# Two-layer edge-gated graph network with edge softmax, batch norm and layer norms

A Trainium2 kernel in raw Bass, and a series of changes to it. Each change is traced through the code, then its result is given.

The index layout (120 transposed columns, two per chunk) fixes 60 edge chunks of 500 edges, 30000 nodes and 50 node chunks of 600 rows. Each edge pass gathers source and destination rows by indirect DMA into three slots, transposes them on TensorE, and runs prefix scans on VectorE (an online softmax in layer 0, a gated sum in layer 1); the rows are then transposed back and the last row of each destination is scattered to DRAM. Node passes with five slots do the batch norm, ELU and residual into `node_table`, and after the second edge pass two layer norms. One `arena` is carved into overlapping views for successive phases, and PSUM banks are reused in pairs. Every engine runs its own stream, and counting semaphores order one engine or DMA against another.

## The inputs

The reference program's inputs, by name, type and shape:

~~~text
x: float32 [30000, 128]
src: int32 [30000]
dst: int32 [30000]
node_vec1: float32 [30000, 1]
L0_gnn_W_fc: float32 [128, 128]
L0_gnn_gamma: float32 [128]
L0_gnn_beta: float32 [128]
L1_gnn_W1: float32 [256, 128]
L1_gnn_b1: float32 [128]
L1_gnn_W2: float32 [128, 1]
L1_gnn_b2: float32 [1]
L1_gnn_gamma: float32 [128]
L1_gnn_beta: float32 [128]
~~~

## The kernel

This version passes the check below.

~~~python
from contextlib import ExitStack
import concourse.bass as bass
from concourse import mybir
F32 = mybir.dt.float32
BF16 = mybir.dt.bfloat16
I32 = mybir.dt.int32
ALU = mybir.AluOpType
ACT = mybir.ActivationFunctionType
P = 128
EPS = 1e-5
N_CONSTS = 12
BN_STEPS = 7
BANK_PAIR = [0, 2, 4, 6, 2]
ACT_NORM_FROM = 3
BIG = 1.6e38
PEELED = 2
ROWS = 125
TPC = 4
CHUNK = ROWS * TPC
ESLOTS = 3
NPART = 120
TPN = 5
NSLOTS = 5
def later(k, n):
    return not isinstance(k, int) or k >= n
def pipeline(eng, count, slots, *stages):
    def step(k, u, i):
        for lag, fn in stages:
            if later(k, lag) and (not isinstance(k, int) or k - lag < count):
                fn(k - lag, (u - lag) % slots, i + (u - lag) // slots)
    for k in range(PEELED * slots):
        step(k, k % slots, k // slots)
    with eng.Fori(PEELED, count // slots) as i:
        for u in range(slots):
            step(i * slots + u, u, i)
    for k in range(count, count + max(lag for lag, _ in stages)):
        step(k, k % slots, k // slots)
def loads_done(i):
    return 16 * (i + 1)
def gnn_two_layers(nc, x, src, dst, snorm, w_fc, gamma0, beta0, w1, b1, w2, b2, gamma1, beta1, out):
    N, D = x.shape
    E = src.shape[0]
    assert N == E and D == P and E % (CHUNK * ESLOTS) == 0
    EC = E // CHUNK
    ET = E // ROWS
    PER_PART = N // NPART
    NCH = PER_PART // TPN
    EROWS = E // NPART
    HALVES = EROWS // ROWS
    assert HALVES == 2 and NCH % NSLOTS == 0 and PER_PART * NPART == N
    keep_dram = nc.dram_tensor("keep_scratch", (E,), BF16, kind="Internal").ap()
    gate_dram = nc.dram_tensor("gate_scratch", (E,), BF16, kind="Internal").ap()
    hout_dram = nc.dram_tensor("hout_scratch", (N, D), F32, kind="Internal").ap()
    x1_dram = nc.dram_tensor("x1_scratch", (N, D), F32, kind="Internal").ap()
    agg_dram = nc.dram_tensor("agg_scratch", (N, D), F32, kind="Internal").ap()
    def node_chunk(table, c):
        return table.rearrange("(p j) f -> p j f", p=NPART)[:, bass.ds(c * TPN, TPN), :]
    with ExitStack() as ctx:
        def sb(name, shape, dt=F32):
            return ctx.enter_context(nc.sbuf_tensor(name, shape, dt))
        def sem(name):
            return ctx.enter_context(nc.semaphore(name))
        def sems(name, n):
            return [sem(f"{name}{i}") for i in range(n)]
        psum = ctx.enter_context(nc.psum_tensor("psum", [P, 8 * 512], F32))
        banks = [psum[:, 512 * i:512 * (i + 1)] for i in range(8)]
        CW = TPN * D
        node_table = sb("node_table", [P, NCH * CW])
        def node_cols(c):
            return node_table[:, bass.ds(c * CW, TPN * NPART)]
        def node_rows(c):
            return node_table[0:NPART, bass.ds(c * CW, CW)].rearrange("p (j f) -> p j f", f=D)
        def node_row(c, j):
            return node_table[0:NPART, bass.ds(c * CW + j * D, D)]
        ARENA = 16400
        arena = sb("arena", [P, ARENA])
        def carve(sizes):
            at, views = 0, []
            for n in sizes:
                views.append(arena[:, at:at + n])
                at += n
            assert at <= ARENA, at
            return views
        SRC, DST, END = range(3)
        idx_all = sb("idx_all", [P, EC + ESLOTS, 3, TPC], I32)
        idx_now = sb("idx_now", [P, ESLOTS, 3, TPC], I32)
        ident = sb("ident", [P, P])
        w_fc_sb = sb("w_fc_sb", [P, P])
        w_fcT = sb("w_fcT", [P, P])
        w1_sb = sb("w1_sb", [P, 2, P])
        w2_col = sb("w2_col", [P, 1])
        w2_wide = sb("w2_wide", [P, P])
        cols = sb("cols", [P, 16])
        b1_col, b2_col, g0_col, be0_col = (cols[:, i:i + 1] for i in range(4))
        eps_col, sd_col, rs_col, a_col, ma_col, b_col, na_col, nb_col = (cols[:, i:i + 1] for i in range(4, 12))
        mv0 = cols[:, 12:14]
        g1_row = sb("g1_row", [NPART, D])
        be1_row = sb("be1_row", [NPART, D])
        snorm_sb = sb("snorm_sb", [NPART, PER_PART])
        A = carve([EROWS] * 9)
        src_i, dst_i, nxt_i, prv_i = (a[0:NPART].bitcast(I32) for a in A[0:4])
        src_f, dst_f, same_f, end_f = (a[0:NPART] for a in A[4:8])
        bf = A[8][0:NPART].bitcast(BF16)
        keep_b, gate_b = bf[:, 0:EROWS], bf[:, EROWS:2 * EROWS]
        ZER = max(TPN, TPC) * D
        V = carve([TPC * D] * 9 + [CHUNK] * 5 + [CHUNK + 1] * 3 + [CHUNK] * 9 + [CHUNK // 2] * 3 + [ZER])
        rows_s = [v.rearrange("p (t f) -> p t f", f=D) for v in V[0:3]]
        rows_d = [v.rearrange("p (t f) -> p t f", f=D) for v in V[3:6]]
        rows_y = [v.rearrange("p (t f) -> p t f", f=D) for v in V[6:9]]
        xsT, xdT, zsT, e_t, delta = V[9:14]
        gmax = V[14:17]
        c_t, ex_t = V[17:19]
        den, num, y_t = V[19:22], V[22:25], V[25]
        hid, att_w = V[12], V[13]
        msg = V[17]
        aggT = V[19:22]
        gate_t = [v.bitcast(BF16) for v in V[26:29]]
        zeros = V[29]
        NV = carve([TPN * D] * (4 * NSLOTS) + [PER_PART * 6] + [PER_PART] * 6)
        relu_c, exp_c = ([v[:, 0:TPN * NPART] for v in NV[NSLOTS * i:NSLOTS * (i + 1)]] for i in (1, 2))
        nview = [v[0:NPART].rearrange("p (j f) -> p j f", f=D) for v in NV[0:4 * NSLOTS]]
        nx, nv, ne, no = (nview[NSLOTS * i:NSLOTS * (i + 1)] for i in range(4))
        st1 = NV[20][0:NPART].rearrange("p (j s) -> p j s", s=6)
        m_s, m_d, v_s, v_q, rstd1, mb1 = (v[0:NPART] for v in NV[21:27])
        st0 = sb("st0", [P, 2 * NCH, 6])
        st3 = sb("st3", [NPART, NSLOTS, TPN, 6])
        st2 = sb("st2", [NPART, NSLOTS, TPN, 6])
        mvA, mvB = (sb(n, [NPART, NSLOTS, TPN, 2]) for n in ("mvA", "mvB"))
        rsA, mbA, rsB, mbB = (sb(n, [NPART, NSLOTS, TPN]) for n in ("rsA", "mbA", "rsB", "mbB"))
        eps_n = sb("eps_n", [NPART, 1])
        consts = sem("consts")
        minus_one = sem("minus_one")
        shifted = sem("shifted")
        ident_zero = sem("ident_zero")
        ident_ready = sem("ident_ready")
        small = sem("small")
        tables = sem("tables")
        idx_turned = sem("idx_turned")
        idx_ready = sem("idx_ready")
        gates_stored = sem("gates_stored")
        zeros_ready = sem("zeros_ready")
        hout_zeroed = sem("hout_zeroed")
        agg_zeroed = sem("agg_zeroed")
        block = ctx.enter_context(nc.Block())
        def edge_sems(n):
            return dict(
                gathered=sems(f"gathered{n}_", ESLOTS), gates=sems(f"gates{n}_", ESLOTS),
                scattered=sems(f"scattered{n}_", ESLOTS), staged=sem(f"staged{n}"),
                turned=sem(f"turned{n}"), copied=sem(f"copied{n}"), product=sem(f"product{n}"),
                zs_copied=sem(f"zs_copied{n}"), weight=sem(f"weight{n}"), y_turned=sem(f"y_turned{n}"),
                y_rows=sem(f"y_rows{n}"), y_ready=sem(f"y_ready{n}"), logit=sem(f"logit{n}"))
        L0, L1 = edge_sems(0), edge_sems(1)
        e_ready, carry_ready, gmax_ready, delta_ready = (sem(s) for s in ("e_ready", "carry_ready", "gmax_ready", "delta_ready"))
        act_step, exps_ready, w_ready, den_ready, num_ready = (sem(s) for s in ("act_step", "exps_ready", "w_ready", "den_ready", "num_ready"))
        rec_ready, ln_small = sem("rec_ready"), sem("ln_small")
        msg_ready = sem("msg_ready")
        hout_loaded = sems("hout_loaded", NSLOTS)
        kept = sem("kept")
        scaled, node_turned, stats0 = sem("scaled"), sem("node_turned"), sem("stats0")
        bn_step, bn_sqrt = sem("bn_step"), sem("bn_sqrt")
        x_loaded = sems("x_loaded", NSLOTS)
        neg_ready, pos_ready, exp_ready, elu_ready, elu_turned, s_ready = (
            sem(s) for s in ("neg_ready", "pos_ready", "exp_ready", "elu_ready", "elu_turned", "s_ready"))
        stats1, ln_step, ln_sqrt, norm_dve, norm_act = (sem(s) for s in ("stats1", "ln_step", "ln_sqrt", "norm_dve", "norm_act"))
        x1_stored = sem("x1_stored")
        agg_loaded = sems("agg_loaded", NSLOTS)
        out_stored = sems("out_stored", NSLOTS)
        n2 = {s: sem("n2_" + s) for s in ("att", "xb", "t", "s", "stA", "mvA", "sdA", "rsA", "mbA", "normA", "stB", "mvB", "sdB", "rsB", "mbB", "normB")}
        @block.sync
        def _(sp):
            col = lambda v: v.rearrange("(p o) -> p o", o=1)
            loads = [(src_i, src.rearrange("(p j) -> p j", p=NPART)),
                     (dst_i, dst.rearrange("(p j) -> p j", p=NPART)),
                     (w_fc_sb[:, :], w_fc), (w1_sb[:, :, :], w1.rearrange("(a k) h -> k a h", a=2)),
                     (w2_col[:, :], w2), (b1_col, col(b1)), (b2_col, b2.partition_broadcast(P)),
                     (g0_col, col(gamma0)), (be0_col, col(beta0)),
                     (g1_row[:, :], gamma1.partition_broadcast(NPART)),
                     (be1_row[:, :], beta1.partition_broadcast(NPART)),
                     (snorm_sb[:, :], snorm.rearrange("(p j) o -> p (j o)", p=NPART))]
            assert len(loads) == N_CONSTS
            for to, fr in loads:
                sp.dma_start(to, fr).then_inc(consts, 16)
            sp.wait_ge(minus_one, 1)
            last = (NPART - 1) * EROWS
            sp.dma_start(nxt_i[0:NPART - 1, :], dst[1:last + 1].rearrange("(p j) -> p j", j=EROWS)).then_inc(shifted, 16)
            sp.dma_start(nxt_i[NPART - 1:NPART, 0:EROWS - 1], dst[last + 1:E].rearrange("(p j) -> p j", p=1)).then_inc(shifted, 16)
            sp.dma_start(prv_i[0:1, 1:EROWS], dst[0:EROWS - 1].rearrange("(p j) -> p j", p=1)).then_inc(shifted, 16)
            sp.dma_start(prv_i[1:NPART, :], dst[EROWS - 1:E - 1].rearrange("(p j) -> p j", j=EROWS)).then_inc(shifted, 16)
            sp.wait_ge(tables, 6)
            sp.dma_start(keep_dram.rearrange("(p j) -> p j", p=NPART), keep_b).then_inc(gates_stored, 16)
            sp.dma_start(gate_dram.rearrange("(p j) -> p j", p=NPART), gate_b).then_inc(gates_stored, 16)
            sp.wait_ge(gates_stored, 32)
            sp.wait_ge(zeros_ready, 1)
            def gate_load(L, table, used, zero=None):
                def step(k, u, i):
                    if later(k, ESLOTS):
                        sp.wait_ge(used, k - ESLOTS + 1)
                    sp.dma_start(gate_t[u][:, 0:CHUNK], table[bass.ds(k * CHUNK, CHUNK)].partition_broadcast(P)).then_inc(L["gates"][u], 16)
                    if zero is not None:
                        sp.dma_start(zero[bass.ds(k * CHUNK, CHUNK), :].rearrange("(p t) f -> p t f", t=TPN),
                                     zeros[0:CHUNK // TPN, 0:CW].rearrange("p (t f) -> p t f", f=D)).then_inc(agg_zeroed, 16)
                return step
            pipeline(sp, EC, ESLOTS, (0, gate_load(L0, gate_dram, gmax_ready, agg_dram)))
            for u in range(ESLOTS):
                sp.wait_ge(L0["scattered"][u], 16 * TPC * (EC // ESLOTS))
            def hout_load(c, u, i):
                if later(c, NSLOTS):
                    sp.wait_ge(scaled, c - NSLOTS + 1)
                sp.dma_start(nx[u], node_chunk(hout_dram, c)).then_inc(hout_loaded[u], 16)
            pipeline(sp, NCH, NSLOTS, (0, hout_load))
            def x_load(c, u, i):
                if later(c, NSLOTS):
                    sp.wait_ge(s_ready, c - NSLOTS + 1)
                sp.dma_start(nx[u], node_chunk(x, c)).then_inc(x_loaded[u], 16)
            sp.wait_ge(scaled, NCH)
            pipeline(sp, NCH, NSLOTS, (0, x_load))
            with sp.Fori(0, NCH) as c:
                sp.wait_ge(norm_dve, c + 1)
                sp.wait_ge(norm_act, c + 1)
                sp.dma_start(node_chunk(x1_dram, c), node_rows(c)).then_inc(x1_stored, 16)
            pipeline(sp, EC, ESLOTS, (0, gate_load(L1, keep_dram, L1["y_ready"])))
            for u in range(ESLOTS):
                sp.wait_ge(L1["scattered"][u], 16 * TPC * (EC // ESLOTS))
            def agg_load(c, u, i):
                if later(c, NSLOTS):
                    sp.wait_ge(n2["normA"], c - NSLOTS + 1)
                sp.dma_start(nx[u], node_chunk(agg_dram, c)).then_inc(agg_loaded[u], 16)
            def out_store(c, u, i):
                sp.wait_ge(n2["normB"], c + 1)
                sp.dma_start(node_chunk(out, c), no[u]).then_inc(out_stored[u], 16)
            pipeline(sp, NCH, NSLOTS, (0, agg_load), (4, out_store))
            for u in range(NSLOTS):
                sp.wait_ge(out_stored[u], 16 * (NCH // NSLOTS))
        @block.gpsimd
        def _(pool):
            pool.memset(nxt_i, -1)
            pool.memset(prv_i, -1).then_inc(minus_one, 1)
            pool.memset(zeros, 0.0).then_inc(zeros_ready, 1)
            pool.memset(ident[:, :], 0.0).then_inc(ident_zero, 1)
            pool.wait_ge(ident_zero, 1)
            pool.affine_select(out=ident[:, :], in_=ident[:, :], compare_op=ALU.not_equal, fill=1.0, base=0,
                               pattern=[[-1, P]], channel_multiplier=1).then_inc(ident_ready, 1)
            def gather(L, table, k, u, i):
                if later(k, ESLOTS):
                    pool.wait_ge(L["turned"], k - ESLOTS + 1)
                    pool.nop(nofuse=True)
                if later(k, 2 * ESLOTS):
                    pool.wait_ge(L["scattered"][u], (i - 1) * 16 * TPC)
                pool.tensor_copy(idx_now[0:ROWS, u, :, :],
                                 idx_all[0:ROWS, bass.ds(k, 1), :, :].rearrange("r o n t -> r (o n) t")).then_inc(L["staged"], 1)
                pool.wait_ge(L["staged"], k + 1)
                pool.nop(nofuse=True)
                for t in range(TPC):
                    for n, rows in ((SRC, rows_s), (DST, rows_d)):
                        pool.indirect_dma_start(
                            out=rows[u][0:ROWS, t, :], out_offset=None, in_=table,
                            in_offset=bass.IndirectOffsetOnAxis(ap=idx_now[0:ROWS, u, n, t:t + 1], axis=0),
                        ).then_inc(L["gathered"][u], 16)
            def scatter(L, table, k, u):
                pool.wait_ge(L["y_rows"], k + 1)
                pool.nop(nofuse=True)
                for t in range(TPC):
                    pool.indirect_dma_start(
                        out=table, out_offset=bass.IndirectOffsetOnAxis(ap=idx_now[0:ROWS, u, END, t:t + 1], axis=0),
                        in_=rows_y[u][0:ROWS, t, :], in_offset=None, bounds_check=N - 1, oob_is_err=False,
                    ).then_inc(L["scattered"][u], 16)
            def edge_pass(L, table, result, zeroed, chunks):
                for k in range(PEELED * ESLOTS):
                    gather(L, table, k, k % ESLOTS, k // ESLOTS)
                    if k == ESLOTS:
                        pool.wait_ge(zeroed, 16 * chunks)
                    if k >= ESLOTS:
                        scatter(L, result, k - ESLOTS, k % ESLOTS)
                with pool.Fori(PEELED, EC // ESLOTS) as i:
                    for u in range(ESLOTS):
                        gather(L, table, i * ESLOTS + u, u, i)
                        scatter(L, result, i * ESLOTS + u - ESLOTS, u)
                for u in range(ESLOTS):
                    pool.wait_ge(L["scattered"][u], (EC // ESLOTS - 1) * 16 * TPC)
                    pool.tensor_copy(idx_now[0:ROWS, u, END, :], idx_all[0:ROWS, EC + u, END, :]).then_inc(L["staged"], 1)
                    pool.wait_ge(L["staged"], EC + u + 1)
                    scatter(L, result, EC - ESLOTS + u, u)
            pool.wait_ge(idx_ready, 3)
            pool.wait_ge(gates_stored, 32)
            edge_pass(L0, x, hout_dram, hout_zeroed, NCH)
            pool.wait_ge(x1_stored, 16 * NCH)
            edge_pass(L1, x1_dram, agg_dram, agg_zeroed, EC)
            def add_rows(c, u, i):
                pool.wait_ge(agg_loaded[u], loads_done(i))
                pool.nop(nofuse=True)
                pool.tensor_tensor(nx[u], nx[u], node_rows(c), ALU.add).then_inc(n2["att"], 1)
                if later(c, NSLOTS):
                    pool.wait_ge(n2["mvB"], c - NSLOTS + 1)
                    pool.nop(nofuse=True)
                pool.tensor_tensor(ne[u], node_rows(c), be1_row[:, :].unsqueeze(1).to_broadcast([NPART, TPN, D]), ALU.add).then_inc(n2["xb"], 1)
            pipeline(pool, NCH, NSLOTS, (0, add_rows))
        @block.tensor
        def _(pe):
            pe.wait_ge(ident_ready, 1)
            pe.wait_ge(consts, 16 * N_CONSTS)
            pe.wait_ge(tables, 3)
            for n, tab in enumerate((src_f, dst_f, end_f)):
                for h in range(HALVES):
                    mm = pe.transpose(banks[n][0:ROWS, h * NPART:(h + 1) * NPART],
                                      tab[:, h * ROWS:(h + 1) * ROWS], ident[0:NPART, 0:NPART])
                mm.then_inc(idx_turned, 1)
            pe.transpose(banks[3][:, 0:P], w_fc_sb[:, :], ident[:, :]).then_inc(idx_turned, 1)
            def turn(L, k, u, i):
                pe.wait_ge(L["gathered"][u], (i + 1) * 32 * TPC)
                if later(k, 1):
                    pe.wait_ge(L["copied"], k)
                for bank, rows in ((0, rows_s), (1, rows_d)):
                    for t in range(TPC):
                        mm = pe.transpose(banks[bank][:, t * ROWS:(t + 1) * ROWS], rows[u][0:ROWS, t, :], ident[0:ROWS, 0:ROWS])
                mm.then_inc(L["turned"], 1)
            def turn_back(L, k, ys):
                pe.wait_ge(L["y_ready"], k + 1)
                if later(k, 1):
                    pe.wait_ge(L["y_rows"], k)
                for t in range(TPC):
                    mm = pe.transpose(banks[4][0:ROWS, t * D:(t + 1) * D], ys[:, t * ROWS:(t + 1) * ROWS], ident[:, :])
                mm.then_inc(L["y_turned"], 1)
            def step0(k, u, i):
                turn(L0, k, u, i)
                pe.wait_ge(L0["copied"], k + 1)
                if later(k, 1):
                    pe.wait_ge(L0["zs_copied"], k)
                    pe.wait_ge(e_ready, k)
                pe.matmul(banks[2][:, 0:CHUNK], w_fcT[:, :], xsT, start=True, stop=True)
                pe.matmul(banks[3][:, 0:CHUNK], w_fcT[:, :], xdT, start=True, stop=True).then_inc(L0["product"], 1)
                if later(k, 1):
                    turn_back(L0, k - 1, y_t)
            pe.wait_ge(idx_ready, 4)
            pipeline(pe, EC, ESLOTS, (0, step0))
            turn_back(L0, EC - 1, y_t)
            def turn_nodes(c, u, i):
                pe.wait_ge(scaled, c + 1)
                if later(c, 2):
                    pe.wait_ge(kept, c - 1)
                pair = BANK_PAIR[u]
                for j in range(TPN):
                    mm = pe.transpose(banks[pair + j // 3][:, (j % 3) * NPART:(j % 3 + 1) * NPART],
                                      nv[u][:, j, :], ident[0:NPART, 0:NPART])
                mm.then_inc(node_turned, 1)
            pe.wait_ge(L0["y_rows"], EC)
            pipeline(pe, NCH, NSLOTS, (0, turn_nodes))
            def turn_elu(c, u, i):
                pe.wait_ge(elu_ready, c + 1)
                if later(c, 2):
                    pe.wait_ge(s_ready, c - 1)
                pair = BANK_PAIR[u]
                for j in range(TPN):
                    mm = pe.transpose(psum[0:NPART, pair * 512 + j * D:pair * 512 + (j + 1) * D],
                                      relu_c[u][:, j * NPART:(j + 1) * NPART], ident[:, :])
                mm.then_inc(elu_turned, 1)
            pipeline(pe, NCH, NSLOTS, (0, turn_elu))
            def step1(k, u, i):
                turn(L1, k, u, i)
                pe.wait_ge(L1["copied"], k + 1)
                if later(k, 1):
                    pe.wait_ge(L1["zs_copied"], k)
                pe.matmul(banks[2][:, 0:CHUNK], w1_sb[:, 0, :], xsT, start=True, stop=False)
                pe.matmul(banks[2][:, 0:CHUNK], w1_sb[:, 1, :], xdT, start=False, stop=True).then_inc(L1["product"], 1)
                if later(k, 1):
                    turn_back(L1, k - 1, aggT[(u - 1) % ESLOTS])
                pe.wait_ge(L1["zs_copied"], k + 1)
                if later(k, 1):
                    pe.wait_ge(L1["weight"], k)
                pe.matmul(banks[3][:, 0:CHUNK], w2_wide[:, :], hid, start=True, stop=True).then_inc(L1["logit"], 1)
            pe.wait_ge(s_ready, NCH)
            pipeline(pe, EC, ESLOTS, (0, step1))
            turn_back(L1, EC - 1, aggT[(EC - 1) % ESLOTS])
        @block.scalar
        def _(act):
            act.wait_ge(zeros_ready, 1)
            with act.Fori(0, NCH) as c:
                act.dma_start(node_chunk(hout_dram, c), zeros[0:NPART, 0:CW].rearrange("p (j f) -> p j f", f=D)).then_inc(hout_zeroed, 16)
            def copy_in(L, k, free, lag):
                act.wait_ge(L["turned"], k + 1)
                if later(k, lag):
                    act.wait_ge(free, k + 1 - lag)
                act.copy(xsT, banks[0][:, 0:CHUNK])
                act.copy(xdT, banks[1][:, 0:CHUNK]).then_inc(L["copied"], 1)
            def copy_rows(L, k, u, i):
                act.wait_ge(L["y_turned"], k + 1)
                if later(k, ESLOTS):
                    act.wait_ge(L["scattered"][u], i * 16 * TPC)
                act.copy(rows_y[u][0:ROWS], banks[4][0:ROWS, :].rearrange("p (t f) -> p t f", f=D)).then_inc(L["y_rows"], 1)
            def step0(k, u, i):
                copy_in(L0, k, L0["product"], 1)
                act.wait_ge(L0["product"], k + 1)
                if later(k, 1):
                    act.wait_ge(w_ready, k)
                act.copy(zsT, banks[2][:, 0:CHUNK]).then_inc(L0["zs_copied"], 1)
                if later(k, 1):
                    copy_rows(L0, k - 1, (u - 1) % ESLOTS, i if u else i - 1)
                act.wait_ge(delta_ready, k + 1)
                if later(k, 1):
                    act.wait_ge(num_ready, k)
                act.activation(c_t, delta, ACT.Relu).then_inc(act_step, 1)
                act.activation(ex_t, delta, ACT.Relu, scale=-1.0).then_inc(act_step, 1)
                act.wait_ge(act_step, 2 * k + 2)
                act.activation(c_t, c_t, ACT.Exp, scale=-1.0)
                act.activation(ex_t, ex_t, ACT.Exp, scale=-1.0).then_inc(exps_ready, 1)
            pipeline(act, EC, ESLOTS, (0, step0))
            copy_rows(L0, EC - 1, (EC - 1) % ESLOTS, EC // ESLOTS - 1)
            def keep_cols(c, u, i):
                act.wait_ge(node_turned, c + 1)
                pair = BANK_PAIR[u]
                act.copy(node_table[:, bass.ds(c * CW, 3 * NPART)], banks[pair][:, 0:3 * NPART])
                act.copy(node_table[:, bass.ds(c * CW + 3 * NPART, 2 * NPART)], banks[pair + 1][:, 0:2 * NPART]).then_inc(kept, 1)
            pipeline(act, NCH, NSLOTS, (0, keep_cols))
            act.wait_ge(bn_step, 1)
            act.activation(sd_col, mv0[:, 1:2], ACT.Sqrt, bias=eps_col).then_inc(bn_sqrt, 1)
            act.wait_ge(bn_step, BN_STEPS)
            def elu(c, u, i):
                if later(c, NSLOTS):
                    act.wait_ge(elu_turned, c - NSLOTS + 1)
                act.activation(exp_c[u], node_cols(c), ACT.Relu, scale=na_col, bias=nb_col).then_inc(neg_ready, 1)
                act.activation(relu_c[u], node_cols(c), ACT.Relu, scale=a_col, bias=b_col).then_inc(pos_ready, 1)
                act.wait_ge(neg_ready, c + 1)
                act.activation(exp_c[u], exp_c[u], ACT.Exp, scale=-1.0).then_inc(exp_ready, 1)
            pipeline(act, NCH, NSLOTS, (0, elu))
            act.wait_ge(ln_step, 3)
            act.activation(v_s, v_q, ACT.Sqrt, bias=eps_n[:, :]).then_inc(ln_sqrt, 1)
            act.wait_ge(ln_step, 5)
            with act.Fori(0, NCH) as c:
                for j in range(ACT_NORM_FROM, TPN):
                    row = node_row(c, j)
                    a = act.activation(row, row, ACT.Identity, bias=mb1[:, bass.ds(c * TPN + j, 1)], scale=rstd1[:, bass.ds(c * TPN + j, 1)])
                a.then_inc(norm_act, 1)
            def step1(k, u, i):
                copy_in(L1, k, msg_ready, 1)
                act.wait_ge(L1["product"], k + 1)
                if later(k, 1):
                    act.wait_ge(L1["logit"], k)
                act.activation(hid, banks[2][:, 0:CHUNK], ACT.Relu, bias=b1_col).then_inc(L1["zs_copied"], 1)
                if later(k, 1):
                    copy_rows(L1, k - 1, (u - 1) % ESLOTS, i if u else i - 1)
                act.wait_ge(L1["logit"], k + 1)
                if later(k, 1):
                    act.wait_ge(msg_ready, k)
                act.activation(att_w, banks[3][:, 0:CHUNK], ACT.Sigmoid, bias=b2_col).then_inc(L1["weight"], 1)
            act.wait_ge(x1_stored, 16 * NCH)
            pipeline(act, EC, ESLOTS, (0, step1))
            copy_rows(L1, EC - 1, (EC - 1) % ESLOTS, EC // ESLOTS - 1)
            def root(mv, rs, ready, done):
                def stage(c, u, i):
                    act.wait_ge(ready, c + 1)
                    act.activation(rs[:, u, :], mv[:, u, :, 1:2].rearrange("p j o -> p (j o)"), ACT.Sqrt, bias=eps_n[:, :]).then_inc(done, 1)
                return stage
            def norm_a(c, u, i):
                act.wait_ge(n2["mbA"], c + 1)
                if later(c, NSLOTS):
                    act.wait_ge(n2["normB"], c - NSLOTS + 1)
                for j in range(TPN):
                    last = act.activation(nv[u][:, j, :], nx[u][:, j, :], ACT.Identity, bias=mbA[:, u, j:j + 1], scale=rsA[:, u, j:j + 1])
                last.then_inc(n2["normA"], 1)
            def norm_b(c, u, i):
                act.wait_ge(n2["mbB"], c + 1)
                if later(c, NSLOTS):
                    act.wait_ge(out_stored[u], 16 * i)
                for j in range(TPN):
                    last = act.activation(no[u][:, j, :], nv[u][:, j, :], ACT.Identity, bias=mbB[:, u, j:j + 1], scale=rsB[:, u, j:j + 1])
                last.then_inc(n2["normB"], 1)
            pipeline(act, NCH, NSLOTS, (0, root(mvA, rsA, n2["mvA"], n2["sdA"])), (1, norm_a),
                     (2, root(mvB, rsB, n2["mvB"], n2["sdB"])), (3, norm_b))
        @block.vector
        def _(dve):
            dve.memset(idx_all[:, 0:ESLOTS, END, :], 0)
            dve.memset(eps_col, EPS)
            dve.memset(eps_n[:, :], EPS)
            dve.wait_ge(consts, 16 * N_CONSTS)
            dve.wait_ge(shifted, 64)
            dve.tensor_copy(src_f, src_i).then_inc(tables, 1)
            dve.tensor_copy(dst_f, dst_i).then_inc(tables, 1)
            dve.tensor_tensor(same_f, dst_i, nxt_i, ALU.is_equal).then_inc(small, 1)
            dve.wait_ge(small, 1)
            dve.wait_ge(tables, 2)
            dve.scalar_tensor_tensor(out=end_f, in0=same_f, scalar=float(N), in1=dst_f, op0=ALU.mult, op1=ALU.add).then_inc(tables, 1)
            dve.tensor_tensor(keep_b, dst_i, prv_i, ALU.is_equal).then_inc(tables, 1)
            dve.tensor_scalar(gate_b, same_f, 2 * BIG, -BIG, ALU.mult, ALU.add).then_inc(tables, 1)
            dve.tensor_copy(w2_wide[:, :], w2_col[:, 0:1].to_broadcast([P, P])).then_inc(tables, 1)
            for n, first in ((SRC, 0), (DST, 0), (END, ESLOTS)):
                dve.wait_ge(idx_turned, n + 1)
                for h in range(HALVES):
                    last = dve.tensor_copy(idx_all[0:ROWS, first:first + EC, n, h::HALVES],
                                           banks[n][0:ROWS, h * NPART:(h + 1) * NPART].rearrange("r (k t) -> r k t", k=EC))
                last.then_inc(idx_ready, 1)
            dve.wait_ge(idx_turned, 4)
            dve.tensor_copy(w_fcT[:, :], banks[3][:, 0:P]).then_inc(idx_ready, 1)
            dve.wait_ge(gates_stored, 32)
            dve.wait_ge(idx_ready, 4)
            dve.memset(gmax[0][:, 0:1], -BIG).then_inc(carry_ready, 1)
            def step0(k, u, i):
                dve.wait_ge(L0["zs_copied"], k + 1)
                dve.tensor_tensor(e_t, banks[3][:, 0:CHUNK], zsT, ALU.mult).then_inc(e_ready, 1)
                prev = gmax[(u - 1) % ESLOTS]
                first = not later(k, 1)
                if not first:
                    dve.wait_ge(gmax_ready, k)
                    dve.tensor_copy(gmax[u][:, 0:1], prev[:, CHUNK:CHUNK + 1]).then_inc(carry_ready, 1)
                dve.wait_ge(e_ready, k + 1)
                dve.wait_ge(L0["gates"][u], loads_done(i))
                dve.tensor_tensor_scan(gmax[u][:, 1:CHUNK + 1], e_t, gate_t[u][:, 0:CHUNK],
                                       -BIG if first else prev[:, CHUNK:CHUNK + 1], ALU.max, ALU.min).then_inc(gmax_ready, 1)
                dve.wait_ge(carry_ready, k + 1)
                dve.wait_ge(gmax_ready, k + 1)
                dve.tensor_tensor(delta, e_t, gmax[u][:, 0:CHUNK], ALU.subtract).then_inc(delta_ready, 1)
                dve.wait_ge(exps_ready, k + 1)
                d, dp = den[u], den[(u - 1) % ESLOTS]
                q, qp = num[u], num[(u - 1) % ESLOTS]
                dve.tensor_tensor(e_t, ex_t, zsT, ALU.mult).then_inc(w_ready, 1)
                dve.tensor_tensor_scan(d, c_t, ex_t, 0.0 if first else dp[:, CHUNK - 1:CHUNK], ALU.mult, ALU.add).then_inc(den_ready, 1)
                dve.wait_ge(w_ready, k + 1)
                dve.tensor_tensor_scan(q, c_t, e_t, 0.0 if first else qp[:, CHUNK - 1:CHUNK], ALU.mult, ALU.add).then_inc(num_ready, 1)
                dve.wait_ge(den_ready, k + 1)
                dve.wait_ge(num_ready, k + 1)
                if later(k, 1):
                    dve.wait_ge(L0["y_turned"], k)
                dve.reciprocal(y_t, d).then_inc(rec_ready, 1)
                dve.wait_ge(rec_ready, k + 1)
                dve.tensor_tensor(y_t, q, y_t, ALU.mult).then_inc(L0["y_ready"], 1)
            pipeline(dve, EC, ESLOTS, (0, step0))
            HALF = TPN * NPART // 2
            def stats(c, u, i):
                dve.wait_ge(kept, c + 1)
                for h in range(2):
                    last = dve.bn_stats(st0[:, bass.ds(2 * c + h, 1), :].rearrange("p o s -> p (o s)"),
                                        node_table[:, bass.ds(c * CW + h * HALF, HALF)])
                last.then_inc(stats0, 1)
            def scale_rows(c, u, i):
                dve.wait_ge(hout_loaded[u], loads_done(i))
                if later(c, NSLOTS):
                    dve.wait_ge(node_turned, c - NSLOTS + 1)
                dve.tensor_tensor(nv[u], nx[u], snorm_sb[:, bass.ds(c * TPN, TPN)].unsqueeze(2).to_broadcast([NPART, TPN, D]), ALU.mult).then_inc(scaled, 1)
            pipeline(dve, NCH, NSLOTS, (0, scale_rows), (2, stats))
            dve.wait_ge(stats0, NCH)
            dve.bn_aggr(mv0, st0[:, :, :].rearrange("p c s -> p (c s)")).then_inc(bn_step, 1)
            dve.wait_ge(bn_sqrt, 1)
            dve.reciprocal(rs_col, sd_col).then_inc(bn_step, 1)
            dve.wait_ge(bn_step, 2)
            dve.tensor_tensor(a_col, g0_col, rs_col, ALU.mult).then_inc(bn_step, 1)
            dve.wait_ge(bn_step, 3)
            dve.tensor_tensor(ma_col, mv0[:, 0:1], a_col, ALU.mult).then_inc(bn_step, 1)
            dve.wait_ge(bn_step, 4)
            dve.tensor_tensor(b_col, be0_col, ma_col, ALU.subtract).then_inc(bn_step, 1)
            dve.wait_ge(bn_step, 5)
            dve.tensor_scalar(na_col, a_col, -1.0, None, ALU.mult).then_inc(bn_step, 1)
            dve.tensor_scalar(nb_col, b_col, -1.0, None, ALU.mult).then_inc(bn_step, 1)
            dve.wait_ge(kept, NCH)
            def add_exp(c, u, i):
                dve.wait_ge(exp_ready, c + 1)
                dve.tensor_tensor(relu_c[u], relu_c[u], exp_c[u], ALU.add).then_inc(elu_ready, 1)
            def finish_rows(c, u, i):
                dve.wait_ge(elu_turned, c + 1)
                dve.wait_ge(x_loaded[u], loads_done(i))
                pair = BANK_PAIR[u]
                dve.scalar_tensor_tensor(out=node_rows(c), in0=psum[0:NPART, pair * 512:pair * 512 + CW].rearrange("p (j f) -> p j f", f=D),
                                         scalar=-1.0, in1=nx[u], op0=ALU.add, op1=ALU.add).then_inc(s_ready, 1)
                dve.wait_ge(s_ready, c + 1)
                for j in range(TPN):
                    last = dve.bn_stats(st1[:, bass.ds(c * TPN + j, 1), :].rearrange("p o s -> p (o s)"), node_row(c, j))
                last.then_inc(stats1, 1)
            pipeline(dve, NCH, NSLOTS, (0, add_exp), (1, finish_rows))
            dve.wait_ge(stats1, NCH)
            me, qe, mo, qo = (st1[:, :, i] for i in (1, 2, 4, 5))
            dve.tensor_tensor(m_s, me, mo, ALU.add).then_inc(ln_small, 1)
            dve.tensor_tensor(m_d, me, mo, ALU.subtract).then_inc(ln_small, 1)
            dve.tensor_tensor(v_s, qe, qo, ALU.add).then_inc(ln_small, 1)
            dve.wait_ge(ln_small, 3)
            dve.tensor_tensor(m_d, m_d, m_d, ALU.mult).then_inc(ln_step, 1)
            dve.tensor_scalar(v_s, v_s, 1.0 / D, None, ALU.mult).then_inc(ln_step, 1)
            dve.wait_ge(ln_step, 2)
            dve.scalar_tensor_tensor(out=v_q, in0=m_d, scalar=0.25, in1=v_s, op0=ALU.mult, op1=ALU.add).then_inc(ln_step, 1)
            dve.wait_ge(ln_sqrt, 1)
            dve.reciprocal(rstd1, v_s).then_inc(ln_step, 1)
            dve.wait_ge(ln_step, 4)
            dve.scalar_tensor_tensor(out=mb1, in0=m_s, scalar=-0.5, in1=rstd1, op0=ALU.mult, op1=ALU.mult).then_inc(ln_step, 1)
            dve.wait_ge(ln_step, 5)
            with dve.Fori(0, NCH) as c:
                for j in range(ACT_NORM_FROM):
                    row = node_row(c, j)
                    a = dve.tensor_scalar(row, row, rstd1[:, bass.ds(c * TPN + j, 1)], mb1[:, bass.ds(c * TPN + j, 1)], ALU.mult, ALU.add)
                a.then_inc(norm_dve, 1)
            def step1(k, u, i):
                dve.wait_ge(L1["weight"], k + 1)
                if later(k, 1):
                    dve.wait_ge(L1["y_ready"], k)
                dve.tensor_tensor(msg, att_w, xsT, ALU.mult).then_inc(msg_ready, 1)
                dve.wait_ge(msg_ready, k + 1)
                dve.wait_ge(L1["gates"][u], loads_done(i))
                if later(k, ESLOTS):
                    dve.wait_ge(L1["y_turned"], k - ESLOTS + 1)
                dve.tensor_tensor_scan(aggT[u], gate_t[u][:, 0:CHUNK], msg,
                                       0.0 if not later(k, 1) else aggT[(u - 1) % ESLOTS][:, CHUNK - 1:CHUNK], ALU.mult, ALU.add).then_inc(L1["y_ready"], 1)
            pipeline(dve, EC, ESLOTS, (0, step1))
            def row_stats(rows, st, mv, c, u, st_sem, mv_sem):
                for j in range(TPN):
                    last = dve.bn_stats(st[:, u, j, :], rows[:, j, :])
                last.then_inc(st_sem, 1)
                dve.wait_ge(st_sem, c + 1)
                dve.nop(nofuse=True)
                for j in range(TPN):
                    last = dve.bn_aggr(mv[:, u, j, :], st[:, u, j, :])
                last.then_inc(mv_sem, 1)
            def stats_a(c, u, i):
                dve.wait_ge(n2["att"], c + 1)
                row_stats(nx[u], st2, mvA, c, u, n2["stA"], n2["mvA"])
            def scale_shift(mv, rs, mb, sd_sem, rs_sem, mb_sem):
                def stage(c, u, i):
                    dve.wait_ge(sd_sem, c + 1)
                    dve.reciprocal(rs[:, u, :], rs[:, u, :]).then_inc(rs_sem, 1)
                    dve.wait_ge(rs_sem, c + 1)
                    dve.scalar_tensor_tensor(out=mb[:, u, :], in0=mv[:, u, :, 0:1].rearrange("p j o -> p (j o)"), scalar=-1.0,
                                             in1=rs[:, u, :], op0=ALU.mult, op1=ALU.mult).then_inc(mb_sem, 1)
                return stage
            def stats_b(c, u, i):
                dve.wait_ge(n2["normA"], c + 1)
                dve.tensor_tensor(nv[u], nv[u], g1_row[:, :].unsqueeze(1).to_broadcast([NPART, TPN, D]), ALU.mult).then_inc(n2["t"], 1)
                dve.wait_ge(n2["xb"], c + 1)
                dve.wait_ge(n2["t"], c + 1)
                dve.tensor_tensor(nv[u], nv[u], ne[u], ALU.add).then_inc(n2["s"], 1)
                dve.wait_ge(n2["s"], c + 1)
                row_stats(nv[u], st3, mvB, c, u, n2["stB"], n2["mvB"])
            pipeline(dve, NCH, NSLOTS, (0, stats_a), (1, scale_shift(mvA, rsA, mbA, n2["sdA"], n2["rsA"], n2["mbA"])),
                     (2, stats_b), (3, scale_shift(mvB, rsB, mbB, n2["sdB"], n2["rsB"], n2["mbB"])))
_INS = ["x", "src", "dst", "node_vec1", "L0_gnn_W_fc", "L0_gnn_gamma", "L0_gnn_beta", "L1_gnn_W1", "L1_gnn_b1",
        "L1_gnn_W2", "L1_gnn_b2", "L1_gnn_gamma", "L1_gnn_beta"]
def kernel(**inputs):
    import numpy as _np
    import concourse.bacc as _bacc
    from concourse import mybir as _mybir
    from concourse.bass_utils import run_bass_kernel_spmd as _run
    nc = _bacc.Bacc("TRN2", target_bir_lowering=False, num_devices=1)
    arrays, args = {}, []
    for name in _INS:
        a = _np.ascontiguousarray(inputs[name])
        arrays[f"in_{name}"] = a
        args.append(nc.dram_tensor(f"in_{name}", a.shape, _mybir.dt.from_np(a.dtype), kind="ExternalInput").ap())
    out = nc.dram_tensor("out_0", inputs["x"].shape, _mybir.dt.float32, kind="ExternalOutput").ap()
    gnn_two_layers(nc, *args, out)
    r = _run(nc, [arrays], core_ids=[0])
    return r.results[0]["out_0"]
~~~

## The check

Each version is built for the chip and then run in the instruction-level simulator with its race detector on. The run must end, and the outputs must be finite and agree with the reference within bounds. A version can fail by a data race (a PSUM bank conflict among them), a semaphore race, a deadlock, NaN or inf, wrong values, a read of memory that it has not written, or a refusal by the build. The simulator fills memory that was never written with NaN and refuses most reads of bytes that still belong to an earlier tile.

## Change 1, to the kernel above

~~~diff
--- before.py
+++ after.py
@@ -336,6 +336,7 @@
             def turn_nodes(c, u, i):
                 pe.wait_ge(scaled, c + 1)
                 if later(c, 2):
+                    pe.wait_ge(stats0, c - 1)
                     pe.wait_ge(kept, c - 1)
                 pair = BANK_PAIR[u]
                 for j in range(TPN):
@@ -522,19 +523,20 @@
                 dve.wait_ge(rec_ready, k + 1)
                 dve.tensor_tensor(y_t, q, y_t, ALU.mult).then_inc(L0["y_ready"], 1)
             pipeline(dve, EC, ESLOTS, (0, step0))
-            HALF = TPN * NPART // 2
-            def stats(c, u, i):
-                dve.wait_ge(kept, c + 1)
-                for h in range(2):
-                    last = dve.bn_stats(st0[:, bass.ds(2 * c + h, 1), :].rearrange("p o s -> p (o s)"),
-                                        node_table[:, bass.ds(c * CW + h * HALF, HALF)])
-                last.then_inc(stats0, 1)
+            def stats(c, u):
+                dve.wait_ge(node_turned, c + 1)
+                pair = BANK_PAIR[u]
+                dve.bn_stats(st0[:, bass.ds(2 * c, 1), :].rearrange("p o s -> p (o s)"), banks[pair][:, 0:3 * NPART])
+                dve.bn_stats(st0[:, bass.ds(2 * c + 1, 1), :].rearrange("p o s -> p (o s)"), banks[pair + 1][:, 0:2 * NPART]).then_inc(stats0, 1)
             def scale_rows(c, u, i):
                 dve.wait_ge(hout_loaded[u], loads_done(i))
                 if later(c, NSLOTS):
                     dve.wait_ge(node_turned, c - NSLOTS + 1)
                 dve.tensor_tensor(nv[u], nx[u], snorm_sb[:, bass.ds(c * TPN, TPN)].unsqueeze(2).to_broadcast([NPART, TPN, D]), ALU.mult).then_inc(scaled, 1)
-            pipeline(dve, NCH, NSLOTS, (0, scale_rows), (2, stats))
+                if later(c, 1):
+                    stats(c - 1, (u - 1) % NSLOTS)
+            pipeline(dve, NCH, NSLOTS, (0, scale_rows))
+            stats(NCH - 1, NSLOTS - 1)
             dve.wait_ge(stats0, NCH)
             dve.bn_aggr(mv0, st0[:, :, :].rearrange("p c s -> p (c s)")).then_inc(bn_step, 1)
             dve.wait_ge(bn_sqrt, 1)
~~~

The change makes `stats` read the transposed nodes from PSUM one step behind `scale_rows`, in runs of 360 and 240 columns, and makes `turn_nodes` wait on `stats0` as well as `kept`. Two things are to be checked: whether each bank pair stays intact until `keep_cols` and `stats`, which may read it together, have finished, and whether `bn_aggr` weights the unequal records in `st0` by their counts.

`turn_nodes` of chunk `c` writes 360 columns of `banks[pair]` and 240 of `banks[pair + 1]`, then raises `node_turned` to `c + 1`. `BANK_PAIR = [0, 2, 4, 6, 2]` brings a pair back after two chunks in the tightest case, u = 4 followed by u = 1. Chunk `c` waits for `stats0` and `kept` at `c - 1`, so both readers of chunk `c - 2` are done and TensorE leaves a live pair alone.

The two readers are not ordered against each other. For chunk 0, `keep_cols` on ScalarE and `stats` on VectorE are both released by `node_turned` at 1. Both then read columns 0 to 359 of bank 0 on all 128 partitions. The Trainium skill's page "PSUM — Partial Sum Buffer" states that two engines on one bank and quadrant collide, reads against reads included, and that colliding reads mostly return wrong data.

`st0` collects 100 records, and `bn_aggr` takes them only after `dve.wait_ge(stats0, NCH)`. The weighting of 360 against 240 lies behind the collision and does not decide.

Verdict: it fails with a data race.

Result: the version failed with a data race.

~~~text
PsumBankConflict: PSUM bank conflict (core 0): Activation READ(psum) and the earlier DVE READ(psum) both use PSUM bank 0, partitions 0-31, and nothing orders them: the earlier instruction is DVE instruction #560 and engine Activation is only synchronized with DVE instructions through #558. Two engines may not access one 2048-byte PSUM bank within the same 32-partition quadrant at the same time, reads included and whether or not their bytes overlap (here partitions 0-127 on DVE and 0-127 on Activation): the bank is one single-ported RAM per partition and the hardware does not arbitrate. On trn2 the NEFF runs to completion and NRT reports TRAINIUM_NC_ERROR_TYPE_PSUM_COLLISION (NRT_EXEC_COMPLETED_WITH_ERR, code 1004), a colliding read can return corrupted data and a colliding Activation or DVE write is mostly dropped; measured for every pairing of a PE write, an Activation read or write and a DVE read or write in one block, clean across quadrants and across banks. Order the two with a semaphore wait, or put them on different banks. (neuron-cc's scheduler fences such pairs, in a pass concourse does not run; Tile serializes the accesses to each PSUM bank.)
[cut]
~~~

## Change 2, to the kernel above

~~~diff
--- before.py
+++ after.py
@@ -197,8 +197,8 @@
                         sp.wait_ge(used, k - ESLOTS + 1)
                     sp.dma_start(gate_t[u][:, 0:CHUNK], table[bass.ds(k * CHUNK, CHUNK)].partition_broadcast(P)).then_inc(L["gates"][u], 16)
                     if zero is not None:
-                        sp.dma_start(zero[bass.ds(k * CHUNK, CHUNK), :].rearrange("(p t) f -> p t f", t=TPN),
-                                     zeros[0:CHUNK // TPN, 0:CW].rearrange("p (t f) -> p t f", f=D)).then_inc(agg_zeroed, 16)
+                        sp.dma_start(zero[bass.ds(k * CHUNK, CHUNK), :].rearrange("(p t) f -> p t f", t=TPC),
+                                     zeros[0:ROWS, 0:TPC * D].rearrange("p (t f) -> p t f", f=D)).then_inc(agg_zeroed, 16)
                 return step
             pipeline(sp, EC, ESLOTS, (0, gate_load(L0, gate_dram, gmax_ready, agg_dram)))
             for u in range(ESLOTS):
~~~

The change reshapes the DMA that zeroes `agg_dram` from 100 partitions of five rows to 125 partitions of four rows per chunk. Two things are to be checked: whether the new views of `agg_dram` and `zeros` match and cover all 500 rows of each chunk, and whether `zeros[0:ROWS, 0:TPC * D]` holds zeros from `zeros_ready` until the last of these DMAs has read it.

The destination slice holds `CHUNK` = 500 rows, and `(p t) f -> p t f` with `t=TPC` makes it 125 x 4 x 128. The source takes 125 partitions and 512 of the 640 columns of `zeros`, also 125 x 4 x 128. Sixty chunks cover 30000 rows, and each DMA adds 16, so `pool.wait_ge(zeroed, 16 * chunks)` asks for the 960 that arrive.

`zeros` is arena columns 13861 to 14500. Its memset fills all 128 partitions, and the sync engine passes `sp.wait_ge(zeros_ready, 1)` before `gate_load`. The other edge-pass views end at column 13860.

The next writer is `bn_stats` into `st1`, columns 12800 to 14299, which VectorE reaches after its waits on `hout_loaded`. By the Trainium skill's page "DMA: Bandwidth & Descriptors", a 125-partition DMA runs on engines 0 to 4 and the later 120-partition `hout_load` on engines 0 to 14, and an engine's semaphore increment lands after all its earlier writes. A full `hout_loaded` count therefore follows the last zeroing DMA.

Verdict: it passes the check.

Result: the version passed the check.

## Change 3, to the kernel above

This one passes the check and is taken as given; a later change starts from it.

~~~diff
--- before.py
+++ after.py
@@ -287,7 +287,6 @@
             edge_pass(L1, x1_dram, agg_dram, agg_zeroed, EC)
             def add_rows(c, u, i):
                 pool.wait_ge(agg_loaded[u], loads_done(i))
-                pool.nop(nofuse=True)
                 pool.tensor_tensor(nx[u], nx[u], node_rows(c), ALU.add).then_inc(n2["att"], 1)
                 if later(c, NSLOTS):
                     pool.wait_ge(n2["mvB"], c - NSLOTS + 1)
~~~

## Change 4, to the kernel above

~~~diff
--- before.py
+++ after.py
@@ -291,7 +291,6 @@
                 pool.tensor_tensor(nx[u], nx[u], node_rows(c), ALU.add).then_inc(n2["att"], 1)
                 if later(c, NSLOTS):
                     pool.wait_ge(n2["mvB"], c - NSLOTS + 1)
-                    pool.nop(nofuse=True)
                 pool.tensor_tensor(ne[u], node_rows(c), be1_row[:, :].unsqueeze(1).to_broadcast([NPART, TPN, D]), ALU.add).then_inc(n2["xb"], 1)
             pipeline(pool, NCH, NSLOTS, (0, add_rows))
         @block.tensor
~~~

The change removes the `pool.nop(nofuse=True)` between the wait on `n2["mvB"]` and the write of `ne[u]` in `add_rows`. Two things are to be checked: whether the `n2["mvB"]` wait alone holds that write until `stats_b` has read the slot's previous contents, and whether the first `NSLOTS` writes of `ne[u]`, which have no such wait, follow every earlier use of those arena bytes.

For `c` of 5 or more, Pool waits for `n2["mvB"]` at `c - 4`, and chunk `c - 5` used the same slot. In `stats_b` VectorE reads `ne[u]` in one add that raises `n2["s"]`, and waits for that count. It then runs five `bn_stats`, waits for `n2["stB"]`, and raises `n2["mvB"]` once, on the last of five `bn_aggr`. A count of `c - 4` therefore means the read of the old `ne[u]` is over. The wait stands directly before the write in Pool's stream, and the nop held no semaphore.

`ne` is arena columns 6400 to 9599. In the second edge pass part of `hid` and all of `att_w` and `msg` lie there. Earlier users of these bytes, in the first edge pass and as `exp_c`, finish before `x1_stored` reaches the 800 that Pool waits for ahead of that pass. Each early `add_rows` first waits for `agg_loaded[u]`, and the sync engine issues those loads only after all three `L1["scattered"]` counts reach 16 * 4 * 20 = 1280.

The last scatter waits for `y_rows` at 60, which follows `y_turned`, `y_ready` (the scan that read `msg`), `msg_ready` (which read `att_w`) and `logit` (which read `hid`). The first five writes come after all of them.

Verdict: it passes the check.

Result: the version passed the check.

## Change 5, to the kernel above

~~~diff
--- before.py
+++ after.py
@@ -336,6 +336,7 @@
             def turn_nodes(c, u, i):
                 pe.wait_ge(scaled, c + 1)
                 if later(c, 2):
+                    pe.wait_ge(stats0, c - 1)
                     pe.wait_ge(kept, c - 1)
                 pair = BANK_PAIR[u]
                 for j in range(TPN):
~~~

The change adds a wait on `stats0` to `turn_nodes`, so that from the third chunk on a transpose also follows the statistics of the chunk two before it. Two things are to be checked: whether `stats` of chunk `c - 2`, which runs at lag 2 behind `scale_rows`, can finish without `turn_nodes` of chunk `c`, and whether `stats0` rises exactly once per chunk.

On VectorE, step `c` runs `scale_rows(c)` and then `stats(c - 2)`. `scale_rows(c)` raises `scaled` to `c + 1` after a wait on `node_turned` at `c - 4`, which is chunk `c - 5`. `stats(c - 2)` waits for `kept` at `c - 1`, so for `keep_cols(c - 2)`, which waits for `node_turned` at `c - 1`, so for `turn_nodes(c - 2)`. The new wait of `turn_nodes(c)` thus leads to no transpose later than that of chunk `c - 2`. The chain steps down by two and ends at chunks 0 and 1, which `later(c, 2)` exempts. No wait returns to `turn_nodes(c)`.

In `stats` the increment `last.then_inc(stats0, 1)` stands outside the loop over `h`, so two `bn_stats` give one count. With lag 2, the ten peeled steps run chunks 0 to 7, the 8 trips of five run chunks 8 to 47, and the two closing steps run 48 and 49. That is 50 counts. `turn_nodes(49)` asks for 48, and `dve.wait_ge(stats0, NCH)` asks for 50; both are reached.

Verdict: it passes the check.

Result: the version passed the check.

## Change 6, on top of change 2

~~~diff
--- before.py
+++ after.py
@@ -190,7 +190,6 @@
             sp.dma_start(keep_dram.rearrange("(p j) -> p j", p=NPART), keep_b).then_inc(gates_stored, 16)
             sp.dma_start(gate_dram.rearrange("(p j) -> p j", p=NPART), gate_b).then_inc(gates_stored, 16)
             sp.wait_ge(gates_stored, 32)
-            sp.wait_ge(zeros_ready, 1)
             def gate_load(L, table, used, zero=None):
                 def step(k, u, i):
                     if later(k, ESLOTS):
@@ -336,6 +335,7 @@
             def turn_nodes(c, u, i):
                 pe.wait_ge(scaled, c + 1)
                 if later(c, 2):
+                    pe.wait_ge(stats0, c - 1)
                     pe.wait_ge(kept, c - 1)
                 pair = BANK_PAIR[u]
                 for j in range(TPN):
@@ -522,19 +522,20 @@
                 dve.wait_ge(rec_ready, k + 1)
                 dve.tensor_tensor(y_t, q, y_t, ALU.mult).then_inc(L0["y_ready"], 1)
             pipeline(dve, EC, ESLOTS, (0, step0))
-            HALF = TPN * NPART // 2
-            def stats(c, u, i):
-                dve.wait_ge(kept, c + 1)
-                for h in range(2):
-                    last = dve.bn_stats(st0[:, bass.ds(2 * c + h, 1), :].rearrange("p o s -> p (o s)"),
-                                        node_table[:, bass.ds(c * CW + h * HALF, HALF)])
-                last.then_inc(stats0, 1)
+            def stats(c, u):
+                dve.wait_ge(node_turned, c + 1)
+                pair = BANK_PAIR[u]
+                dve.bn_stats(st0[:, bass.ds(2 * c, 1), :].rearrange("p o s -> p (o s)"), banks[pair][:, 0:3 * NPART])
+                dve.bn_stats(st0[:, bass.ds(2 * c + 1, 1), :].rearrange("p o s -> p (o s)"), banks[pair + 1][:, 0:2 * NPART]).then_inc(stats0, 1)
             def scale_rows(c, u, i):
                 dve.wait_ge(hout_loaded[u], loads_done(i))
                 if later(c, NSLOTS):
                     dve.wait_ge(node_turned, c - NSLOTS + 1)
                 dve.tensor_tensor(nv[u], nx[u], snorm_sb[:, bass.ds(c * TPN, TPN)].unsqueeze(2).to_broadcast([NPART, TPN, D]), ALU.mult).then_inc(scaled, 1)
-            pipeline(dve, NCH, NSLOTS, (0, scale_rows), (2, stats))
+                if later(c, 1):
+                    stats(c - 1, (u - 1) % NSLOTS)
+            pipeline(dve, NCH, NSLOTS, (0, scale_rows))
+            stats(NCH - 1, NSLOTS - 1)
             dve.wait_ge(stats0, NCH)
             dve.bn_aggr(mv0, st0[:, :, :].rearrange("p c s -> p (c s)")).then_inc(bn_step, 1)
             dve.wait_ge(bn_sqrt, 1)
~~~

The change drops the sync engine's wait on `zeros_ready`, moves `stats` to read PSUM one step behind `scale_rows`, and adds a `stats0` wait to `turn_nodes`. Two things are to be checked: whether the `zeros` memset is ordered before the DMAs in `gate_load` that read it, and whether `turn_nodes` rewrites a bank pair only after both `keep_cols` and `stats` have read it.

Pool runs `pool.memset(prv_i, -1).then_inc(minus_one, 1)` and next `pool.memset(zeros, 0.0).then_inc(zeros_ready, 1)`. The sync engine now waits on `minus_one` 1, `tables` 6 and `gates_stored` 32. `minus_one` covers Pool only up to the memset before `zeros`. The six `tables` counts come from VectorE after `consts`, `shifted` and `small`, and `shifted` needs nothing of Pool beyond `minus_one`. `gates_stored` counts the sync engine's own two stores. At k = 0 `gate_load` has no further wait, so its DMA of `zeros[0:ROWS, 0:TPC * D]` is unordered against the memset and can copy unwritten bytes into 500 rows of `agg_dram`.

`turn_nodes` waits for `stats0` and `kept` at `c - 1`, and a bank pair returns after two chunks or more, so rewriting is safe. A second fault stands beside it: `keep_cols` and `stats` both start at `node_turned` of `c + 1` and read the same banks from two engines, a collision by the Trainium skill's PSUM page. It comes later, because `hout_load`, which feeds `scaled` and `node_turned`, follows the `gate_load` pipeline.

Verdict: it fails with a data race.

Result: the version failed with a data race.

~~~text
RaceCondition: Single-core race (core 0)
READ(arena) without proper synchronization with prior op WRITE(arena) which is Pool instruction #7, but this READ is only synchronized with Pool instructions through #6. The current op is SDMA packets on HWDGE queue of SP (qSPDynamicHW) engines 0,1,2,3,4 (#19 on engine 0).
Prior Instruction I-516 :  PL Memset out=[dt.float32@arena_set+13861:[[16400, 128], [1, 640]]] mode=Const constant=0  update:S[zeros_ready]++1
Current Instruction I-74 :  SP DMACopy out=[dt.float32@agg_scratch_set:[[512, 125], [1, 512]]] in=[dt.float32@arena_set+13861:[[16400, 125], [1, 512]]] queue=qSPDynamicHW mode=Copy oob_is_err=True cce_op=AluOpType.bypass single_packet=False ant_dge_precooked=True  update:S[agg_zeroed]+=16
~~~

## Change 7, on top of change 3

~~~diff
--- before.py
+++ after.py
@@ -190,7 +190,6 @@
             sp.dma_start(keep_dram.rearrange("(p j) -> p j", p=NPART), keep_b).then_inc(gates_stored, 16)
             sp.dma_start(gate_dram.rearrange("(p j) -> p j", p=NPART), gate_b).then_inc(gates_stored, 16)
             sp.wait_ge(gates_stored, 32)
-            sp.wait_ge(zeros_ready, 1)
             def gate_load(L, table, used, zero=None):
                 def step(k, u, i):
                     if later(k, ESLOTS):
@@ -290,7 +289,6 @@
                 pool.tensor_tensor(nx[u], nx[u], node_rows(c), ALU.add).then_inc(n2["att"], 1)
                 if later(c, NSLOTS):
                     pool.wait_ge(n2["mvB"], c - NSLOTS + 1)
-                    pool.nop(nofuse=True)
                 pool.tensor_tensor(ne[u], node_rows(c), be1_row[:, :].unsqueeze(1).to_broadcast([NPART, TPN, D]), ALU.add).then_inc(n2["xb"], 1)
             pipeline(pool, NCH, NSLOTS, (0, add_rows))
         @block.tensor
@@ -335,6 +333,7 @@
             def turn_nodes(c, u, i):
                 pe.wait_ge(scaled, c + 1)
                 if later(c, 2):
+                    pe.wait_ge(stats0, c - 1)
                     pe.wait_ge(kept, c - 1)
                 pair = BANK_PAIR[u]
                 for j in range(TPN):
@@ -521,19 +520,20 @@
                 dve.wait_ge(rec_ready, k + 1)
                 dve.tensor_tensor(y_t, q, y_t, ALU.mult).then_inc(L0["y_ready"], 1)
             pipeline(dve, EC, ESLOTS, (0, step0))
-            HALF = TPN * NPART // 2
-            def stats(c, u, i):
-                dve.wait_ge(kept, c + 1)
-                for h in range(2):
-                    last = dve.bn_stats(st0[:, bass.ds(2 * c + h, 1), :].rearrange("p o s -> p (o s)"),
-                                        node_table[:, bass.ds(c * CW + h * HALF, HALF)])
-                last.then_inc(stats0, 1)
+            def stats(c, u):
+                dve.wait_ge(node_turned, c + 1)
+                pair = BANK_PAIR[u]
+                dve.bn_stats(st0[:, bass.ds(2 * c, 1), :].rearrange("p o s -> p (o s)"), banks[pair][:, 0:3 * NPART])
+                dve.bn_stats(st0[:, bass.ds(2 * c + 1, 1), :].rearrange("p o s -> p (o s)"), banks[pair + 1][:, 0:2 * NPART]).then_inc(stats0, 1)
             def scale_rows(c, u, i):
                 dve.wait_ge(hout_loaded[u], loads_done(i))
                 if later(c, NSLOTS):
                     dve.wait_ge(node_turned, c - NSLOTS + 1)
                 dve.tensor_tensor(nv[u], nx[u], snorm_sb[:, bass.ds(c * TPN, TPN)].unsqueeze(2).to_broadcast([NPART, TPN, D]), ALU.mult).then_inc(scaled, 1)
-            pipeline(dve, NCH, NSLOTS, (0, scale_rows), (2, stats))
+                if later(c, 1):
+                    stats(c - 1, (u - 1) % NSLOTS)
+            pipeline(dve, NCH, NSLOTS, (0, scale_rows))
+            stats(NCH - 1, NSLOTS - 1)
             dve.wait_ge(stats0, NCH)
             dve.bn_aggr(mv0, st0[:, :, :].rearrange("p c s -> p (c s)")).then_inc(bn_step, 1)
             dve.wait_ge(bn_sqrt, 1)
~~~

The change drops the sync engine's `zeros_ready` wait and the nop after the `n2["mvB"]` wait, moves `stats` to PSUM, and adds a `stats0` wait to `turn_nodes`. Two things are to be checked: whether the waits among `scaled`, `node_turned`, `kept` and `stats0` can all be met, and whether the remaining waits order the `zeros` memset before the zeroing DMAs in `gate_load`.

VectorE's step `c` runs `scale_rows(c)`, then `stats(c - 1)`, which waits for `node_turned` at `c`. That needs `turn_nodes(c - 1)`, which asks for `scaled` at `c`, raised in step `c - 1`, and for `stats0` and `kept` at `c - 2`. `stats(c - 3)` ran in step `c - 2`, and `keep_cols(c - 3)` waits for `turn_nodes(c - 3)`. Every wait points to earlier work, so all can be met. A fault remains there: `keep_cols` and `stats` of one chunk read the same PSUM banks, released by the same `node_turned` count and unordered.

The zeroing DMAs come earlier, since `hout_load` follows the `gate_load` pipeline. Each reads `zeros[0:CHUNK // TPN, 0:CW]`, 100 partitions by 640 columns. Before the first, the sync engine waits on `minus_one`, `tables` and `gates_stored`. `minus_one` is raised by the memset of `prv_i`, one Pool instruction ahead of the memset of `zeros`. The `tables` and `gates_stored` counts depend on Pool only through `minus_one`, and `act.wait_ge(zeros_ready, 1)` holds ScalarE alone. Nothing orders the memset before the DMA's read of `zeros`, and that race is met first.

Verdict: it fails with a data race.

Result: the version failed with a data race.

~~~text
RaceCondition: Single-core race (core 0)
READ(arena) without proper synchronization with prior op WRITE(arena) which is Pool instruction #7, but this READ is only synchronized with Pool instructions through #6. The current op is SDMA packets on HWDGE queue of SP (qSPDynamicHW) engines 0,1,2,3,4,5,6,7,8,9 (#19 on engine 0).
Prior Instruction I-516 :  PL Memset out=[dt.float32@arena_set+13861:[[16400, 128], [1, 640]]] mode=Const constant=0  update:S[zeros_ready]++1
Current Instruction I-74 :  SP DMACopy out=[dt.float32@agg_scratch_set:[[640, 100], [1, 640]]] in=[dt.float32@arena_set+13861:[[16400, 100], [1, 640]]] queue=qSPDynamicHW mode=Copy oob_is_err=True cce_op=AluOpType.bypass single_packet=False ant_dge_precooked=True  update:S[agg_zeroed]+=16
~~~
